# A change to a kernel

A Trainium2 kernel in raw Bass. Each change is traced through the code before it is run; then its result is given, and at the end why.

## The inputs

The reference program's inputs, by name, type and shape:

~~~text
x: float32 [2048, 256]
adj: int32 [2048, 2048]
L0_gnn_in_W: float32 [256, 256]
L0_gnn_in_b: float32 [256]
L0_gnn_out_W: float32 [256, 256]
L0_gnn_out_b: float32 [256]
L0_gnn_r_W: float32 [256, 768]
L0_gnn_r_b: float32 [256]
L0_gnn_z_W: float32 [256, 768]
L0_gnn_z_b: float32 [256]
L0_gnn_h_W: float32 [256, 768]
L0_gnn_h_b: float32 [256]
L0_gnn_o1_W: float32 [256, 256]
L0_gnn_o1_b: float32 [256]
L0_gnn_o2_W: float32 [256, 256]
L0_gnn_o2_b: float32 [256]
L1_gnn_w_self: float32 [256, 256]
L1_gnn_w_neigh: float32 [256, 256]
~~~

## The kernel

This version passes the check below. Parts that the changes do not touch are left out, as marked.

~~~python
from contextlib import ExitStack
import concourse.bass as bass
from concourse import mybir
ALU = mybir.AluOpType
ACT = mybir.ActivationFunctionType
AX = mybir.AxisListType
F32 = mybir.dt.float32
F16 = mybir.dt.float16
F8 = mybir.dt.float8e4
I32 = mybir.dt.int32
P = 128
N = 2048
D = 256
# ... lines 14 to 17 left out
CHUNKS = N // CHUNK
# ... lines 19 to 76 left out
def gnn_kernel(nc, x, adj, in_W, in_b, out_W, out_b, r_W, r_b, z_W, z_b, h_W, h_b,
               o1_W, o1_b, o2_W, o2_b, w_self, w_neigh, out):
    ctx = ExitStack()
    with ctx:
# ... lines 81 to 83 left out
        def sem(name):
            return ctx.enter_context(nc.semaphore(name))
# ... lines 86 to 151 left out
        x1 = late32[:, 4096:8192].rearrange("p (t d) -> p t d", d=D)
        h2 = late32[:, 8192:12288].rearrange("p (t d) -> p t d", d=D)
# ... lines 154 to 193 left out
        c_summed = sem("c_summed")
        c_ready = sem("c_ready")
        norms_ready = sem("norms_ready")
        h0_scaled = sem("h0_scaled")
        h0_dve = sem("h0_dve")
        h0_pool = sem("h0_pool")
        x_turned = sem("x_turned")
        state_first = sem("state_first")
        first_hi = sem("first_hi")
        first_split = sem("first_split")
        adj_cast = sem("adj_cast")
        adj_turned = sem("adj_turned")
        adj_t_ready = sem("adj_t_ready")
        cols_folded = sem("cols_folded")
        cols_summed = sem("cols_summed")
        deg_top_ready = sem("deg_top_ready")
        deg_top_spread = sem("deg_top_spread")
        diag_in = sem("diag_in")
        diag_out = sem("diag_out")
        deg_spread = sem("deg_spread")
        deg_ready = sem("deg_ready")
        u_scale_ready = sem("u_scale_ready")
        scales_ready = sem("scales_ready")
        sum0_done = sem("sum0_done")
        sum0_parked = sem("sum0_parked")
        uv0_hi = sem("uv0_hi")
        uv0_split = sem("uv0_split")
        pool_chain = sem("pool_chain")
        x_built = [sem(f"x_built{n}") for n in range(4)]
        done = {k: sem(f"done_{k}") for k in PRODUCT}
        p1_kept = sem("p1_kept")
        p5_kept = sem("p5_kept")
        u2_kept = sem("u2_kept")
        u3_kept = sem("u3_kept")
        c11_added = sem("c11_added")
        c12_added = sem("c12_added")
        c22_added = sem("c22_added")
        uv_hi = [sem(f"uv_hi{c}") for c in range(4)]
        uv_split = [sem(f"uv_split{c}") for c in range(4)]
        s_hi = sem("s_hi")
        s_split = sem("s_split")
        gate_summed = sem("gate_summed")
        gate_biased = sem("gate_biased")
        gate_on = sem("gate_on")
        rs_ready = sem("rs_ready")
        rs_hi = sem("rs_hi")
        rs_split = sem("rs_split")
        state_new = sem("state_new")
        base_copied = sem("base_copied")
        comb_dve = sem("comb_dve")
        turned = sem("turned")
        left_hi = sem("left_hi")
        left_split = sem("left_split")
        xr_loaded = sem("xr_loaded")
        head_loaded = sem("head_loaded")
        ones_ready = sem("ones_ready")
        xb_ready = sem("xb_ready")
        head_maxed = sem("head_maxed")
        head_max_summed = sem("head_max_summed")
        head_scaled = sem("head_scaled")
        head_turned = sem("head_turned")
        head_hi = sem("head_hi")
        head_split = sem("head_split")
        neigh_ready = sem("neigh_ready")
        final_hi = sem("final_hi")
        final_split = sem("final_split")
        o2_ready = sem("o2_ready")
        norm_ready = sem("norm_ready")
        h2t_hi = sem("h2t_hi")
        h2t_split = sem("h2t_split")
        wsum_summed = sem("wsum_summed")
        wsum_ready = sem("wsum_ready")
        th_summed = sem("th_summed")
        th_ready = sem("th_ready")
        o2_summed = sem("o2_summed")
        o2_taken = sem("o2_taken")
        h2_ready = sem("h2_ready")
        h2_turned = sem("h2_turned")
        h2col_ready = sem("h2col_ready")
        s_summed = sem("s_summed")
# ... lines 274 to 280 stand in the diff
        def tile_cols(base, b, e):
            return slice(base + 256 * b + e, base + 256 * b + 256, 2)
        def set_no(t, p, d):
            return 4 * (t - 1) + 2 * p + d
        def rows_of(src, c):
            return src[chunk_of(c), :].rearrange("(b p e) d -> p b e d", p=P, e=2)
        def moving(d, p, piece, t):
            if d == 0:
                return Xu8[:, p, piece, t // 2, :, t % 2]
            return Xv[:, p, t, piece, :]
        def gate_bank(pos, n):
            q, m = GATES[n]
            return bank[RZ_BANKS[pos % 2 if q != Z else 1 - pos % 2][m]]
        def early_sum(g):
            p, d, q, f = GROUPS0[g]
            return sums[p][:, 2 * q + f, :]
        def column_tile(n, p):
            return Xu8[:, p, n // HALF:n // HALF + 3:2, (n % HALF) // 2, :, n % 2]
        def x_piece(d, p, piece):
            if d == 0:
                return Xu[:, p, piece, :].rearrange("p (t n) -> p t n", t=HALF)
            return Xv[:, p, :, piece, :]
        def left_source(i):
            h, piece = LEFTS[i]
            src = scratch[:, COMB_SLOT[piece], :] if piece in COMBS else \
                bank[BASE_BANKS[BASES.index((h, piece))]]
            return src.rearrange("p (t n) -> p t n", n=P)
        FIRST_LEFT = [(0, 0, L11), (1, 0, L21), (0, 1, L12), (1, 1, L22)]
        block = ctx.enter_context(nc.Block())
        @block.sync
        def _(sp):
            for s, src in enumerate((in_W, out_W)):
                sp.dma_start(inw[:, s, :, :], src.rearrange("(k p) d -> p k d", p=P)).then_inc(in_w_loaded, 16)
            for q, src in enumerate((r_W, z_W, h_W)):
                sp.dma_start(wst[q], src.rearrange("(m p) k -> p m k", p=P)).then_inc(gate_w_loaded[q], 16)
            for i, src in enumerate((in_b, out_b, r_b, z_b, h_b, o1_b)):
                sp.dma_start(bias_rows[FT * i:FT * i + FT, :], src.rearrange("(m p) -> m p", p=P)).then_inc(biases_loaded, 16)
            for c in range(CHUNKS):
                for b in range(2):
                    sp.dma_start(xs[:, 4 * c + 2 * b:4 * c + 2 * b + 2, :], rows_of(x, c)[:, b]).then_inc(x_loaded[c], 16)
            rows = adj.rearrange("(b p e) n -> b e p n", p=P, e=2)
            for i, it in enumerate(ROWS):
                if i >= STAGING:
                    sp.wait_ge(adj_cast, i - STAGING + 1)
                sp.dma_start(a_in[:, i % STAGING, :], rows[it // 2, it % 2]).then_inc(adj_loaded[i % STAGING], 16)
            sp.wait_ge(done["P4"], 4 * (STEPS - 1))
            for w, src in enumerate((o1_W, w_self, o2_W, w_neigh)):
                sp.dma_start(head_n[:, w, :, :], src.rearrange("(g p) d -> p g d", p=P)).then_inc(head_loaded, 16)
            sp.dma_start(o2b_all, o2_b.rearrange("(a d) -> a d", a=1).broadcast_to([P, D])).then_inc(head_loaded, 16)
            for c in range(CHUNKS):
# ... lines 331 to 337 stand in the diff
            sp.wait_ge(stored, 16 * 2 * CHUNKS)
        @block.gpsimd
        def _(pool):
            nc.gpsimd.memset(ident[:, :], 0.0).then_inc(ident_zeroed, 1)
            nc.gpsimd.memset(ones16[:, :], 1.0)
            nc.gpsimd.memset(ones32[:, :], 1.0).then_inc(ones_ready, 1)
            pool.wait_ge(ident_zeroed, 1)
            nc.gpsimd.affine_select(out=ident[:, :], in_=ident[:, :], compare_op=ALU.not_equal, fill=1.0,
                                    base=0, pattern=[[-1, P]], channel_multiplier=1).then_inc(ident_ready, 1)
            pool.wait_ge(ident_ready, 1)
            nc.gpsimd.tensor_copy(ident16[:, :], ident[:, :]).then_inc(ident16_ready, 1)
            def diag_row(i):
                it = ROWS[i]
                pos = PER_CHUNK * ORDER.index(it // PER_CHUNK) + it % PER_CHUNK
                pool.wait_ge(adj_cast, i + 1)
                nc.gpsimd.tensor_scalar(deg[:, 0, tile_cols(0, it // 2, it % 2)], ident16[:, :],
                                        deg_col[:, pos:pos + 1], None, ALU.mult).then_inc(diag_in, 1)
            def diag_column(n):
                pool.wait_ge(cols_summed, COLUMNS.index(n) + 1)
                nc.gpsimd.tensor_scalar(deg[:, 1, tile_cols(0, n // 2, n % 2)], ident16[:, :],
                                        dcol2[:, n:n + 1], None, ALU.mult).then_inc(diag_out, 1)
            def first_norm(j):
                pool.wait_ge(norms_ready, 1)
                nc.gpsimd.tensor_scalar(xs[:, j, :], xs[:, j, :], mv[:, j, 0:1], rstd0[:, j:j + 1],
                                        ALU.subtract, ALU.mult).then_inc(h0_pool, 1)
            def build(kinds):
                p, d = 1, 1
                for k in kinds:
                    for i in range(HALF):
                        piece = [x_piece(d, p, j)[:, i, :] for j in range(7)]
                        if k == T1:
                            pool.wait_ge(sum0_done, 16)
                            ins = nc.gpsimd.tensor_tensor(piece[T1], piece[X12], piece[X11], ALU.subtract, saturate=False)
                        elif k == T3:
                            ins = nc.gpsimd.tensor_tensor(piece[T3], piece[X22], piece[X12], ALU.subtract, saturate=False)
                        elif k == T2:
                            pool.wait_ge(pool_chain, i + 1)
                            ins = nc.gpsimd.tensor_tensor(piece[T2], piece[T3], piece[X11], ALU.add, saturate=False)
                        else:
                            pool.wait_ge(pool_chain, HALF + i + 1)
                            ins = nc.gpsimd.tensor_tensor(piece[T4], piece[X21], piece[T2], ALU.subtract, saturate=False)
                        if k in (T3, T2):
                            ins.then_inc(pool_chain, 1)
                        elif i == HALF - 1:
                            ins.then_inc(x_built[2 * p + d], 1)
            def add_c22(n):
                pool.wait_ge(u3_kept, n + 1)
                nc.gpsimd.tensor_tensor(scratch[:, 2, :], scratch[:, 2, :], scratch[:, 3, :],
                                        ALU.add).then_inc(c22_added, 1)
            pool.wait_ge(ident16_ready, 1)
            first_norm(8)
            first_norm(9)
            pool.wait_ge(c_ready, 1)
            for i in range(TILES):
                diag_row(i)
            for n in COLUMNS:
                diag_column(n)
            pool.wait_ge(uv0_split, EARLY)
            pool.wait_ge(x_turned, 2 * CHUNKS)
            build((T3, T2, T4))
            for t in range(1, STEPS):
                for p in range(2):
                    for d in range(2):
                        add_c22(set_no(t, p, d))
                    if t == 1 and p == 0:
                        pool.wait_ge(gate_on, G * CHUNKS + 2)
                        build((T1,))
            pool.wait_ge(head_loaded, 16 * 5)
# ... lines 406 to 411 stand in the diff
                it = ROWS[i]
                t, j = it % HALF, it // HALF
                act.wait_ge(adj_loaded[i % STAGING], 16 * (i // STAGING + 1))
                c, k = it // PER_CHUNK, it % PER_CHUNK
                pos = PER_CHUNK * ORDER.index(c) + k
                nc.scalar.activation(Xv[:, :, t, j:j + 3:2, :].rearrange("p c i n -> p i c n"),
                                     a_in[:, i % STAGING, :].rearrange("p (i c n) -> p i c n", i=2, c=2),
                                     ACT.Copy, accum_out=deg_col[:, pos:pos + 1],
                                     saturate=False).then_inc(adj_cast, 1)
            def take_turned(q):
                b = TURN_W_BANKS[q]
                act.wait_ge(w_turned, q + 1)
                nc.scalar.activation(rwt[:, :, :, q * D:(q + 1) * D].rearrange("p s k (m n) -> p m (s k) n", m=FT),
                                     psum[:, b:b + 2, :].rearrange("p m (j n) -> p m j n", n=P),
                                     ACT.Copy).then_inc(rwt_ready, 1)
            def park_combined(q):
                act.wait_ge(w_combined, q + 1)
                for h in range(2):
                    ins = nc.scalar.activation(wc[q][h], bank[COMBINED_BANKS[q] + h], ACT.Copy)
                ins.then_inc(wc_parked, 1)
            def combined(q):
                act.wait_ge(sigma_ready, 1)
                act.wait_ge(wc_parked, q + 1)
                for h in range(2):
                    ins = nc.scalar.activation(W16[:, HI, q, 2 * h:2 * h + 2, :].rearrange("p k n -> p (k n)"),
                                               wc[q][h], ACT.Copy, scale=sigma[:, q:q + 1])
                ins.then_inc(wc_hi, 1)
            def own_weights(q):
                act.wait_ge(own_w_turned, q + 1)
                act.wait_ge(sigma_ready, 1)
                nc.scalar.activation(W16[:, HI, q, 4:6, :].rearrange("p k n -> p (k n)"), bank[OWN_W_BANKS[q]],
                                     ACT.Copy, scale=sigma[:, q:q + 1]).then_inc(own_w_hi, 1)
            def first_norm(first, final):
                act.wait_ge(norms_ready, 1)
                for j in range(first, final):
                    ins = nc.scalar.activation(xs[:, j, :], xs[:, j, :], ACT.Relu, bias=shift0[:, j:j + 1],
                                               scale=rstd0[:, j:j + 1])
                ins.then_inc(h0_scaled, 1)
            def take_biases():
                act.wait_ge(biases_turned, 1)
                nc.scalar.activation(biases[:, :], bank[1][:, 4 * UNITS:4 * UNITS + 6 * FT], ACT.Copy).then_inc(biases_ready, 1)
            def first_left(i):
                f, h, piece = FIRST_LEFT[i]
                act.wait_ge(h0_dve, h + 1)
                act.wait_ge(h0_scaled, h + 1)
                if h == 1:
                    act.wait_ge(h0_pool, 2)
                nc.scalar.activation(Lp[:, HI, piece, :, :], xs[:, HALF * h:HALF * h + HALF, f * P:(f + 1) * P],
                                     ACT.Relu).then_inc(first_hi, 1)
            def deg_taken(i):
                act.wait_ge(deg_spread, i + 1)
                nc.scalar.activation(deg[:, i % 2, chunk_of(ORDER[i // 2])], bank[DEG_BANKS[i]],
                                     ACT.Copy).then_inc(deg_ready, 1)
            def sum_column(n):
                act.wait_ge(cols_folded, COLUMNS.index(n) + 1)
                nc.scalar.activation(folded[:, n, :].bitcast(F8), folded[:, n, :].bitcast(F8), ACT.Copy,
                                     accum_out=dcol2[:, n:n + 1], saturate=False).then_inc(cols_summed, 1)
            def park_sum(g):
                act.wait_ge(sum0_done, g + 1)
                act.wait_ge(own_w_turned, 3)
                nc.scalar.activation(early_sum(g), bank[GROUP0_BANKS[g]], ACT.Copy).then_inc(sum0_parked, 1)
            def split_uv0(i):
                g = SPLITS0[i]
                p, d, q, f = GROUPS0[g]
                if g < EARLY:
                    act.wait_ge(sum0_parked, g + 1)
                    src = early_sum(g)
                else:
                    act.wait_ge(sum0_done, g + 1)
                    src = bank[GROUP0_BANKS[g]]
                if p == 1:
                    act.wait_ge(gate_summed, G * (1 if q == 1 else 2))
                nc.scalar.activation(uv[:, 4 * q + 2 * d + f, HI, :], src, ACT.Copy,
                                     scale=u_scale[:, 0:1]).then_inc(uv0_hi, 1)
            def keep(kind, slot, ready, what, n, free):
                act.wait_ge(done[kind], n + 1)
                if n >= 1:
                    act.wait_ge(free, n)
                nc.scalar.activation(scratch[:, slot, :], what, ACT.Copy).then_inc(ready, 1)
            def keep_p1(t, p, d):
# ... lines 492 to 691 left out
                sum_column(n)
            park_sum(6)
            act.wait_ge(u_scale_ready, 1)
            for i in range(4):
                split_uv0(i)
            park_sum(7)
            deg_taken(0)
            deg_taken(1)
            split_uv0(4)
            for i in range(2, 6):
                deg_taken(i)
            split_uv0(5)
            deg_taken(6)
            deg_taken(7)
            act.wait_ge(scales_ready, 1)
            split_state(0)
            split_uv0(6)
            split_uv0(7)
            chunk(0)
            chunk(1)
            for i in range(8, 16):
                split_uv0(i)
            chunk(2)
            chunk(3)
            finish_left(0)
            for t in range(1, STEPS):
                act.wait_ge(left_split, NT * t)
                keep_p1(t, 0, 0)
                split_uv(t, 0, 0, C11)
                keep_p5(t, 0, 0)
                keep_u2(t, 0, 0)
                split_uv(t, 0, 0, C12)
                keep_u3(t, 0, 0)
                split_uv(t, 0, 0, C22)
                keep_p1(t, 0, 1)
                split_uv(t, 0, 0, C21)
                keep_p5(t, 0, 1)
                keep_u2(t, 0, 1)
                split_uv(t, 0, 1, C12)
                keep_u3(t, 0, 1)
                split_uv(t, 0, 1, C22)
                split_uv(t, 0, 1, C11)
                split_uv(t, 0, 1, C21)
                chunk(CHUNKS * t)
                chunk(CHUNKS * t + 1)
                for d in range(2):
                    keep_p1(t, 1, d)
                    keep_p5(t, 1, d)
                    split_uv(t, 1, d, C11)
                    if d == 1 and t < STEPS - 1:
                        split_left(t, 0)
                        split_left(t, 1)
                    keep_u2(t, 1, d)
                    split_uv(t, 1, d, C12)
                    keep_u3(t, 1, d)
                    split_uv(t, 1, d, C22)
                    split_uv(t, 1, d, C21)
                chunk(CHUNKS * t + 2)
                chunk(CHUNKS * t + 3)
                if t < STEPS - 1:
                    finish_left(t)
            hidden_on(1)
            split_final(CHUNKS - 1)
            hidden_on(2)
            hidden_on(3)
            def normalise(c):
                act.wait_ge(norm_ready, c // 2 + 1)
                for j in range(4 * c, 4 * c + 4):
                    ins = nc.scalar.activation(h2[:, j, :], x1[:, j, :], ACT.Relu, bias=shift[:, j:j + 1],
                                               scale=rstd[:, j:j + 1])
                ins.then_inc(h2_ready, 1)
            def turned_h2(c):
                for f, b in enumerate(H2_BANKS[c]):
                    act.wait_ge(h2_turned, FT * c + f + 1)
                    nc.scalar.activation(h2t[:, HI, f, chunk_of(c)], bank[b], ACT.Copy,
                                         scale=HEAD_SCALE).then_inc(h2t_hi, 1)
            def park(c):
                act.wait_ge(h2col_ready, c // 2 + 1)
                for b in range(2 * c, 2 * c + 2):
                    act.wait_ge(self_summed, b + 1)
                    nc.scalar.activation(h2[:, 2 * b:2 * b + 2, :],
                                         bank[OWN_BANKS[b % 4]].rearrange("p (t d) -> p t d", d=D),
                                         ACT.Copy, scale=head_inv[:, SELF:SELF + 1]).then_inc(self_parked, 1)
            normalise(0)
            normalise(1)
            turned_h2(0)
            act.wait_ge(wsum_summed, 1)
            nc.scalar.activation(wsum_all, bank[3][:, 0:D], ACT.Copy).then_inc(wsum_ready, 1)
            turned_h2(1)
            normalise(2)
            normalise(3)
            park(0)
            turned_h2(2)
            turned_h2(3)
            for c in range(1, CHUNKS):
                park(c)
        @block.vector
        def _(dve):
            chain = [0]
            def link(ins):
                chain[0] += 1
                ins.then_inc(dve_chain, 1)
                dve.wait_ge(dve_chain, chain[0])
            def inverse_root(sl):
                nc.vector.tensor_scalar(half_v[:, sl], mv[:, sl, 1], EPS, -0.5, ALU.add, ALU.mult)
                link(nc.vector.tensor_scalar(tmp[:, sl], mv[:, sl, 1], EPS, None, ALU.add))
                link(nc.vector.tensor_scalar(rstd[:, sl].bitcast(I32), tmp[:, sl].bitcast(I32), 1, None,
                                             ALU.logical_shift_right))
                link(nc.vector.tensor_scalar(rstd[:, sl].bitcast(I32), rstd[:, sl].bitcast(I32), -1.0,
                                             float(RSQRT_GUESS), ALU.mult, ALU.add))
                for _ in range(3):
                    link(nc.vector.tensor_tensor(tmp[:, sl], rstd[:, sl], rstd[:, sl], ALU.mult))
                    link(nc.vector.tensor_tensor(tmp[:, sl], tmp[:, sl], half_v[:, sl], ALU.mult))
                    link(nc.vector.scalar_tensor_tensor(rstd[:, sl], tmp[:, sl], 1.5, rstd[:, sl],
                                                        ALU.add, ALU.mult))
            def power_of_two(dst, src, exponent):
                link(nc.vector.tensor_scalar(dst.bitcast(I32), src.bitcast(I32), EXP_MASK, None, ALU.bitwise_and))
                link(nc.vector.tensor_scalar(dst.bitcast(I32), dst.bitcast(I32), -1.0, (exponent + 254) * MANT,
                                             ALU.mult, ALU.add))
            def stats_of(c):
                dve.wait_ge(x_loaded[c], 16 * 2)
                if c >= 1:
                    dve.wait_ge(dve_chain, chain[0])
                for j in range(4):
                    ins = nc.vector.bn_stats(stats[:, j, :], xs[:, 4 * c + j, :])
                link(ins)
                for j in range(4):
                    ins = nc.vector.bn_aggr(mv[:, 4 * c + j, :], stats[:, j, :])
                link(ins)
            def gate_max(q):
                dve.wait_ge(gate_w_loaded[q], 16)
                nc.vector.tensor_reduce(wmax[:, q:q + 1], wst[q].rearrange("p m k -> p (m k)"), AX.X, ALU.max,
                                        apply_absolute_value=True).then_inc(w_maxed, 1)
            def low_combined(q):
                dve.wait_ge(wc_hi, q + 1)
                for h in range(2):
                    ins = nc.vector.scalar_tensor_tensor(W16[:, LO, q, 2 * h:2 * h + 2, :].rearrange("p k n -> p (k n)"),
                                                         wc[q][h], sigma[:, q:q + 1],
                                                         W16[:, HI, q, 2 * h:2 * h + 2, :].rearrange("p k n -> p (k n)"),
                                                         ALU.mult, ALU.subtract)
                ins.then_inc(wc_split, 1)
            def low_own(q):
                dve.wait_ge(own_w_hi, q + 1)
                nc.vector.scalar_tensor_tensor(W16[:, LO, q, 4:6, :].rearrange("p k n -> p (k n)"),
                                               bank[OWN_W_BANKS[q]], sigma[:, q:q + 1],
                                               W16[:, HI, q, 4:6, :].rearrange("p k n -> p (k n)"),
                                               ALU.mult, ALU.subtract).then_inc(own_w_split, 1)
            def first_low(i):
                f, h, piece = FIRST_LEFT[i]
                dve.wait_ge(first_hi, (1, 3, 2, 4)[i])
                nc.vector.scalar_tensor_tensor(Lp[:, LO, piece, :, :],
                                               xs[:, HALF * h:HALF * h + HALF, f * P:(f + 1) * P], 0.0,
                                               Lp[:, HI, piece, :, :], ALU.max, ALU.subtract).then_inc(first_split, 1)
            def first_state(i):
                c, f = divmod(i, FT)
                dve.wait_ge(x_turned, i + 1)
                nc.vector.tensor_scalar(state_t[:, f, chunk_of(c)].rearrange("p (b n e) -> p b e n", b=2, e=2),
                                        bank[X_BANKS[i % 2]].rearrange("p (b e n) -> p b e n", b=2, e=2),
                                        0.0, 1.0 / STATE_SCALE, ALU.max, ALU.mult).then_inc(state_first, 1)
            def take_adj(i):
                it = ROWS[i]
                I, b, e = it // HALF, (it // 2) % 4, it % 2
                dve.wait_ge(adj_turned, i + 1)
                first = 256 * (b % 2) + e
                nc.vector.tensor_copy(
                    Xu16[:, b // 2, 2 * I:2 * I + 2, :, first:first + 255:2].rearrange("p h b n -> p (h b) n"),
                    bank[RING[i % 3]].bitcast(F16).rearrange("p (k n) -> p k n", n=P)).then_inc(adj_t_ready, 1)
            def normalise0(c):
                for j in range(4 * c, 4 * c + 4):
                    ins = nc.vector.tensor_scalar(xs[:, j, :], xs[:, j, :], mv[:, j, 0:1], rstd0[:, j:j + 1],
                                                  ALU.subtract, ALU.mult)
                ins.then_inc(h0_dve, 1)
            def fold_columns(n):
                nc.vector.tensor_tensor(folded[:, n, :].bitcast(F8).rearrange("p (q n) -> p q n", q=2),
                                        column_tile(n, 0), column_tile(n, 1), ALU.add,
                                        saturate=False).then_inc(cols_folded, 1)
            dve.wait_ge(in_w_loaded, 16 * 2)
            nc.vector.tensor_reduce(wmax[:, 3:4], inw.rearrange("p s k n -> p (s k n)"), AX.X, ALU.max,
                                    apply_absolute_value=True).then_inc(w_maxed, 1)
# ... lines 871 to 881 left out
            inverse_root(slice(0, TILES))
# ... lines 883 to 894 left out
            nc.vector.tensor_scalar(sigma[:, :].bitcast(I32), sigma[:, :].bitcast(I32), -1.0, (14 + 254) * MANT,
                                    ALU.mult, ALU.add).then_inc(sigma_ready, 1)
# ... lines 897 to 958 left out
            def build(count):
                for d, p, k, i in BUILD[built[0]:built[0] + count]:
# ... lines 961 to 972 left out
                    elif k == T2:
                        dve.wait_ge(dve_chain, made[d, p, T3, i])
                        ins = nc.vector.tensor_tensor(piece[T2], piece[T3], piece[X11], ALU.add, saturate=False)
# ... lines 976 to 993 left out
            def add_c11(t, p, d):
# ... lines 995 to 997 left out
                nc.vector.tensor_tensor(scratch[:, 0, :], bank[SET_BANKS[d][2]], scratch[:, 0, :],
                                        ALU.add).then_inc(c11_added, 1)
            def add_c12(t, p, d):
# ... lines 1001 to 1003 left out
                nc.vector.tensor_tensor(scratch[:, 1, :], bank[SET_BANKS[d][1]], scratch[:, 1, :],
                                        ALU.add).then_inc(c12_added, 1)
# ... lines 1006 to 1020 left out
            def add_degrees(K, n):
# ... lines 1022 to 1026 left out
                link(nc.vector.scalar_tensor_tensor(b, deg[:, 0, cols], c_gate[:, u, 0:1], b, ALU.mult, ALU.add))
                nc.vector.scalar_tensor_tensor(b, deg[:, 1, cols], c_gate[:, u, 1:2], b,
                                               ALU.mult, ALU.add).then_inc(gate_biased, 1)
# ... lines 1030 to 1055 left out
            def combine_left(t, h, piece):
                base = 8 * t + 4 * h
                block = {k: bank[BASE_BANKS[BASES.index((h, k))]] for k in (L11, L12, L22, L21)}
                if piece == S1:
                    dve.wait_ge(base_copied, 4 * t + (1 if h == 0 else 4))
                    dve.wait_ge(turned, NB * t + (3 if h == 0 else 8))
                    if h == 0:
# ... lines 1063 to 1065 left out
                        ins = nc.vector.tensor_tensor(scratch[:, 0, :], block[L22], scratch[:, 3, :], ALU.add)
                    else:
                        dve.wait_ge(left_split, NT * t + 7)
                        ins = nc.vector.tensor_tensor(scratch[:, 0, :], block[L21], scratch[:, 0, :], ALU.add)
# ... lines 1070 to 1243 left out
                split_uv(t, 0, 1, C11)
                split_uv(t, 0, 1, C21)
                chunk(CHUNKS * t)
                chunk(CHUNKS * t + 1)
                between(len(BUILD))
                for d in range(2):
                    add_c11(t, 1, d)
                    split_uv(t, 1, d, C11)
                    if d == 1 and t < STEPS - 1:
                        split_left(t, 0)
                        split_left(t, 1)
                    add_c12(t, 1, d)
                    split_uv(t, 1, d, C12)
                    split_uv(t, 1, d, C22)
                    split_uv(t, 1, d, C21)
                chunk(CHUNKS * t + 2)
                chunk(CHUNKS * t + 3)
                if t < STEPS - 1:
                    finish_left(t)
            def first_layer(c):
                for j in range(2):
                    b = 2 * c + j
                    dve.wait_ge(xb_ready, 2 * b + 2)
                    dve.wait_ge(o2_summed, b + 1)
                    rows = slice(2 * b, 2 * b + 2)
                    nc.vector.tensor_tensor(x1[:, rows, :], bank[OUT_BANKS[b]].rearrange("p (t d) -> p t d", d=D),
                                            xr[:, rows, :], ALU.add).then_inc(o2_taken, 1)
                dve.wait_ge(o2_taken, 2 * c + 2)
                for j in range(4):
                    ins = nc.vector.bn_stats(stats[:, j, :], x1[:, 4 * c + j, :])
                link(ins)
                for j in range(4):
                    ins = nc.vector.bn_aggr(mv[:, 4 * c + j, :], stats[:, j, :])
                link(ins)
            def norms(pair):
                sl = slice(8 * pair, 8 * pair + 8)
                inverse_root(sl)
                nc.vector.scalar_tensor_tensor(shift[:, sl], mv[:, sl, 0], -1.0, rstd[:, sl],
                                               ALU.mult, ALU.mult).then_inc(norm_ready, 1)
            def split_column(i):
                dve.wait_ge(h2_ready, 2 * i + 2)
                cols = h2[:, 8 * i:8 * i + 8, 0].rearrange("p (k j) -> p k j", k=2)
                link(nc.vector.tensor_scalar(h2col[:, i, 0:2, :, 0], cols, HEAD_SCALE, None, ALU.mult))
                link(nc.vector.scalar_tensor_tensor(h2col[:, i, 0:2, :, 1], cols, HEAD_SCALE, h2col[:, i, 0:2, :, 0],
                                                    ALU.mult, ALU.subtract))
                link(nc.vector.tensor_tensor(h2sum[:, :], cols[:, 0, :], cols[:, 1, :], ALU.add))
                link(nc.vector.tensor_scalar(h2col[:, i, 2, :, 0], h2sum[:, :], HEAD_SCALE, None, ALU.mult))
                nc.vector.tensor_scalar(h2col[:, i, 3, :, :], h2col[:, i, 1, :, :], -1.0, None, ALU.mult)
                nc.vector.scalar_tensor_tensor(h2col[:, i, 2, :, 1], h2sum[:, :], HEAD_SCALE, h2col[:, i, 2, :, 0],
                                               ALU.mult, ALU.subtract).then_inc(h2col_ready, 1)
            def split_h2(c):
                for f, b in enumerate(H2_BANKS[c]):
                    dve.wait_ge(h2t_hi, FT * c + f + 1)
                    nc.vector.scalar_tensor_tensor(h2t[:, LO, f, chunk_of(c)], bank[b], HEAD_SCALE,
                                                   h2t[:, HI, f, chunk_of(c)],
                                                   ALU.mult, ALU.subtract).then_inc(h2t_split, 1)
            split_final(CHUNKS - 1)
            first_layer(0)
            first_layer(1)
            norms(0)
            first_layer(2)
            split_column(0)
            first_layer(3)
            norms(1)
            split_h2(0)
            split_h2(1)
            split_column(1)
            split_h2(2)
            split_h2(3)
            nc.vector.tensor_scalar(deg_col[:, :], deg_col[:, :], 0.0, 1.0 / HEAD_SCALE, ALU.is_gt, ALU.mult)
            dve.wait_ge(s_summed, 1)
            link(nc.vector.tensor_reduce(s_col[:, :], bank[3][:, 0:2 * TILES].rearrange("p (t s) -> p t s", s=2),
                                         AX.X, ALU.add))
            link(nc.vector.tensor_tensor(s_col[:, :], s_col[:, :], deg_col[:, :], ALU.mult))
            dve.wait_ge(wsum_ready, 1)
            flat = "p t d -> p (t d)"
            def add_neighbours(b):
                dve.wait_ge(self_parked, b + 1)
                for n in (2 * b, 2 * b + 1):
                    ins = nc.vector.scalar_tensor_tensor(h2[:, n, :], wsum_all, s_col[:, n:n + 1], h2[:, n, :],
# ... lines 1324 to 1336 stand in the diff
            def turn_w(q):
                pe.wait_ge(gate_w_loaded[q], 16)
                if q == 2:
                    pe.wait_ge(rwt_ready, 1)
                for m in range(FT):
                    for k in range(4):
                        last = nc.tensor.transpose(bank[TURN_W_BANKS[q] + m][:, k * P:(k + 1) * P],
                                                   wst[q][:, m, k * P:(k + 1) * P], ident[:, :])
                last.then_inc(w_turned, 1)
            def turn_own_w(q):
                pe.wait_ge(wc_parked, 2 if q == 0 else 3)
                for k in range(FT):
                    for m in range(FT):
                        last = nc.tensor.transpose(bank[OWN_W_BANKS[q]][:, k * D + m * P:k * D + (m + 1) * P],
                                                   wst[q][:, m, (4 + k) * P:(5 + k) * P], ident[:, :])
                last.then_inc(own_w_turned, 1)
            def combine(q):
                pe.wait_ge(rwt_ready, q + 1)
                if q == 2:
                    pe.wait_ge(wc_parked, 1)
                for i in range(4):
                    s, kt = divmod(i, FT)
                    b = COMBINED_BANKS[q] + i // 2
                    for k in range(FT):
                        last = mm(bank[b][:, (i % 2) * D:(i % 2 + 1) * D], inw[:, s, k, kt * P:(kt + 1) * P],
                                  rwt[:, s, k, q * D:(q + 1) * D], start=(k == 0), stop=(k == FT - 1))
                last.then_inc(w_combined, 1)
            def bias_sums():
                pe.wait_ge(biases_ready, 1)
                for u in range(UNITS):
                    for s in range(2):
                        for k in range(FT):
                            last = mm(bank[1][:, 2 * u + s:2 * u + s + 1], rwt[:, s, k, u * P:(u + 1) * P],
                                      bcol[:, s, k:k + 1], start=(k == 0), stop=(k == FT - 1))
                last.then_inc(c_summed, 1)
            def turn_x(i):
                c, f = divmod(i, FT)
                if c == 0:
                    pe.wait_ge(h0_dve, 1)
                elif c == 1:
                    pe.wait_ge(h0_scaled, 1)
                elif c == 2:
                    pe.wait_ge(h0_pool, 2)
                    pe.wait_ge(h0_scaled, 2)
                else:
                    pe.wait_ge(h0_dve, 2)
                if i >= 2:
                    pe.wait_ge(state_first, i - 1)
                else:
                    pe.wait_ge(own_w_split, 3)
                for j in range(4):
                    last = nc.tensor.transpose(bank[X_BANKS[i % 2]][:, j * P:(j + 1) * P],
                                               xs[:, 4 * c + j, f * P:(f + 1) * P], ident[:, :])
                last.then_inc(x_turned, 1)
            def turn_adj(i):
                it = ROWS[i]
                t, j = it % HALF, it // HALF
                pe.wait_ge(adj_cast, i + 1)
                if i >= 3:
                    pe.wait_ge(adj_t_ready, i - 2)
                for k in range(8):
                    last = nc.tensor.transpose(bank[RING[i % 3]].bitcast(F16)[:, k * P:(k + 1) * P],
                                               Xv16[:, (k % 4) // 2, t, 2 * (k // 4) + j, (k % 2) * P:(k % 2 + 1) * P],
                                               ident16[:, :])
                last.then_inc(adj_turned, 1)
            def group0(g, first, final):
                p, d, q, f = GROUPS0[g]
                b = GROUP0_BANKS[g]
                for i in range(first, final):
                    j, t, part = i // 16, i // 2 % 8, i % 2
                    if g < 2 and i % 16 == 0:
                        pe.wait_ge(first_split, ((1, 2), (3, 4))[g][j])
                    left = (L11 if j == 0 else L12) if f == 0 else (L21 if j == 0 else L22)
                    last = mm(bank[b], Lp[:, part, left, t, :], moving(d, p, 2 * q + j, t),
                              start=(i == 0), stop=(i == 31))
                if final == 32:
                    last.then_inc(sum0_done, 1)
            def whole_group0(g):
                if g in (0, 1):
                    pe.wait_ge(sigma_ready if g == 0 else c_ready, 1)
# ... lines 1417 to 1724 left out
            def turn_h2(c):
                pe.wait_ge(h2_ready, c + 1)
                for f, b in enumerate(H2_BANKS[c]):
# ... lines 1728 to 1731 left out
                    for j in range(4):
                        last = nc.tensor.transpose(bank[b][:, j * P:(j + 1) * P],
                                                   h2[:, 4 * c + j, f * P:(f + 1) * P], ident[:, :])
# ... lines 1735 to 1805 left out
~~~

## The check

Each version is built for the chip and then run in the instruction-level simulator with its race detector on. The run must end, and the outputs must be finite and agree with the reference within bounds. A version can fail by a data race, a semaphore race, a deadlock, NaN or inf, wrong values, a read of memory that it has not written, or a refusal by the build. The simulator fills memory that was never written with NaN and refuses most reads of bytes that still belong to an earlier tile. The race detector takes semaphore waits and drains, with what follows from them, as order. Queue order serves between TensorE's matmuls and transposes, except in the row-tile case below; on another engine it does not order a compute instruction's write after an earlier compute instruction's read, whatever the distance. It also counts as data races, when nothing orders them, two engines on one PSUM bank and 32-partition quadrant, reads included; two matmuls from different row tiles of one tiling mode into one bank and quadrant; and two Pool instructions in which different Q7 cores both read or both write the same 16 partitions, the cores being counted from each operand's start partition. A wait on an engine's compute instruction covers its earlier compute instructions. Most reads of SBUF or PSUM bytes last written under another tensor's name are refused, padding included.

## Change 1, to the kernel above

~~~diff
--- before.py
+++ after.py
@@ -274,7 +274,8 @@
         self_summed = sem("self_summed")
         self_parked = sem("self_parked")
         both_added = sem("both_added")
-        out_ready = sem("out_ready")
+        out_even = sem("out_even")
+        out_odd = sem("out_odd")
         stored = sem("stored")
         def chunk_of(c):
             return slice(c * CHUNK, (c + 1) * CHUNK)
@@ -331,7 +332,7 @@
                 sp.dma_start(xr[:, 4 * c:4 * c + 4, :].rearrange("p (b e) d -> p b e d", e=2),
                              rows_of(x, ORDER[c])).then_inc(xr_loaded, 16)
             for b in range(2 * CHUNKS):
-                sp.wait_ge(out_ready, b + 1)
+                sp.wait_ge(out_odd if b % 2 else out_even, b // 2 + 1)
                 first = ORDER[b // 2] * CHUNK + (b % 2) * 256
                 sp.dma_start(out[first:first + 256, :].rearrange("(p e) d -> p e d", e=2),
                              x1[:, 2 * b:2 * b + 2, :]).then_inc(stored, 16)
@@ -406,6 +407,12 @@
             pool.wait_ge(xr_loaded, 16 * CHUNKS)
             for t in range(TILES):
                 nc.gpsimd.tensor_tensor(xr[:, t, :], xr[:, t, :], o2b_all, ALU.add).then_inc(xb_ready, 1)
+            flat = "p t d -> p (t d)"
+            for b in range(0, 2 * CHUNKS, 2):
+                rows = slice(2 * b, 2 * b + 2)
+                pool.wait_ge(both_added, b + 1)
+                nc.gpsimd.scalar_tensor_tensor(x1[:, rows, :].rearrange(flat), h2[:, rows, :].rearrange(flat), 0.0,
+                                               x1[:, rows, :].rearrange(flat), ALU.max, ALU.add).then_inc(out_even, 1)
         @block.scalar
         def _(act):
             def cast(i):
@@ -1324,13 +1331,14 @@
                                                          ALU.mult, ALU.add)
                 ins.then_inc(both_added, 1)
             add_neighbours(0)
-            for b in range(2 * CHUNKS):
+            for b in range(1, 2 * CHUNKS, 2):
+                add_neighbours(b)
                 if b + 1 < 2 * CHUNKS:
                     add_neighbours(b + 1)
                 dve.wait_ge(both_added, b + 1)
                 rows = slice(2 * b, 2 * b + 2)
                 nc.vector.scalar_tensor_tensor(x1[:, rows, :].rearrange(flat), h2[:, rows, :].rearrange(flat), 0.0,
-                                               x1[:, rows, :].rearrange(flat), ALU.max, ALU.add).then_inc(out_ready, 1)
+                                               x1[:, rows, :].rearrange(flat), ALU.max, ALU.add).then_inc(out_odd, 1)
         @block.tensor
         def _(pe):
             mm = nc.tensor.matmul
~~~

### Trace

1. Hunks in diff order.
- Semaphores: `out_ready` goes; `out_even` and `out_odd` come in, a net gain of one.
- SP store loop: the wait becomes `out_odd if b % 2 else out_even` at `b // 2 + 1`; the stored slices of `x1` are unchanged.
- Pool tail: after the `xb_ready` loop, a loop over b = 0, 2, 4, 6 waits on `both_added` and runs `scalar_tensor_tensor` over `h2` and `x1`, incrementing `out_even`.
- DVE tail: the loop runs b = 1, 3, 5, 7, calls `add_neighbours(b)` and then `add_neighbours(b + 1)`, and increments `out_odd`.

2. Semaphore budget and names. The Trainium skill gives 256 hardware semaphores per NeuronCore, of which some are reserved. The printed names with their lists come to under that, though some declarations are left out; a rise of one is small. Every printed use of `out_ready` is replaced: the declaration, the SP wait and the DVE increment. Whether an unprinted line still uses it cannot be seen. `flat` is defined in Pool's function before use, and in DVE's function before `add_neighbours`.

3. Constants. `rows = slice(2 * b, 2 * b + 2)` gives 512 elements per partition. `x1` is `late32[:, 4096:8192]` with d = 256, so 16 row tiles; b = 7 uses 14:16. That gives CHUNKS = 4 (four row tiles per chunk), 2 * CHUNKS = 8 blocks.

4. DVE loop by hand. Before the loop, `add_neighbours(0)` makes `both_added` 1.
- b = 1: `add_neighbours(1)`, `add_neighbours(2)` bring it to 3; the wait is for 2; rows 2:4 are finished; `out_odd` = 1.
- b = 3: blocks 3 and 4 bring it to 5; the wait is for 4; `out_odd` = 2.
- b = 5: blocks 5 and 6 bring it to 7; the wait is for 6.
- b = 7: block 7 brings it to 8; `b + 1 < 8` is false; the wait is for 8; `out_odd` = 4.

Is any block added twice or missed? The sequence is 0, 1, 2, ..., 7, each once and in the old order.

5. Waits lost with the even DVE iterations: `both_added` at 1, 3, 5, 7. They served DVE's own reads of `h2` blocks 0, 2, 4, 6. Those reads move to Pool, which takes `pool.wait_ge(both_added, b + 1)` with 1, 3, 5, 7. Remaining DVE reads of odd blocks keep 2, 4, 6, 8. Increments come only from DVE, in queue order, and the first n are exactly blocks 0 to n-1. No other increment can satisfy a wait, so the mapping of count to block is single-valued.

6. SP loop by hand. b = 0 waits `out_even` 1 (Pool block 0); b = 1 waits `out_odd` 1 (DVE block 1); b = 2 waits `out_even` 2 (Pool block 2); b = 3 waits `out_odd` 2; b = 6 waits `out_even` 4; b = 7 waits `out_odd` 4. Could a single counter have been met by the wrong engine? With two, each has one incrementing engine, so each value names one block. The final `stored` wait for 16 * 8 matches eight DMAs.

7. Pool read of `h2` against its writers. ACT writes it in `park(c)` and increments `self_parked`; DVE waits `dve.wait_ge(self_parked, b + 1)`, rewrites rows `2 * b, 2 * b + 1`, and the second instruction increments `both_added`. The first of the pair is covered because a wait on an engine's compute instruction covers its earlier compute instructions. Pool block 2 reads `h2` rows 4 and 5 after count 3, which includes block 2. Concurrent DVE work at that moment is on block 3 or later, rows 6 and up: disjoint. Nothing later rewrites `h2` rows 4 and 5 in printed lines, so Pool's read meets no later write.

8. Pool read and write of `x1`. The value was written by DVE in `first_layer`, all before `add_neighbours`, so `both_added` covers it. The readers of these rows before Pool's write are ACT's `normalise`, and DVE's `bn_stats`. Can Pool overwrite `x1` while ACT still reads it? `normalise(0)` to `normalise(3)` precede or surround `park`: the ACT order prints `normalise(2)`, `normalise(3)`, then `park(0)`. `self_parked` from `park(0)` therefore follows all normalise instructions; DVE waits on it, then increments `both_added`, then Pool starts. That chain closes the write-after-read. DVE's `bn_stats` reads are closed by `link` and by `both_added`.

9. In-place operands. Pool writes `x1` rows that it reads in the same instruction, with identical patterns, element for element, as DVE did. Different blocks touch disjoint rows, so no Pool instruction depends on a previous one in this loop. The Trainium skill warns that Q7 cores do not wait for one another between Pool instructions; here every operand covers partitions 0 to 127 from start partition 0, so core k stays on its own 16 partitions.

10. Pool's earlier accesses in the same bytes. `late32` looks like a view over storage that other phases used, and its definition is left out. Could Pool's own earlier `build` reads race with its new `x1` write, given that queue order does not order that? The `xb_ready` increments come after the builds; DVE's `first_layer` waits `xb_ready` up to 16 before it writes `x1`, and Pool then waits on `both_added` from later DVE instructions. The loop through DVE orders it. `xr` is read by DVE's `first_layer` and never by the new code.

11. Progress. Does Pool block something DVE needs? All 16 `xb_ready` increments are issued before Pool's first new wait, and the last requirement is `xb_ready` 16 at b = 7. `add_neighbours` waits for ACT and PE, none of which waits on `out_even` in printed lines. No cycle is formed; the old loop had the same DVE adds without waiting on Pool.

12. Legality. Both tensor inputs and the output are `late32` slices in SBUF, so the Trainium skill's ban on GpSimd with a PSUM operand does not bite. The dtype is fp32 and the scalar is an immediate 0.0. Is `scalar_tensor_tensor` itself accepted on `nc.gpsimd`? No printed Pool line uses it; Pool does run `tensor_scalar` with two operations and `tensor_tensor`. The Trainium skill does not say that this form is refused or supported there. This remains the one open risk.

13. Values. `max(h2, 0) + x1` is the same formula on either engine. Contention for the shared read interface costs time only.

14. Weighing. The dataflow, the counts and the reuse orders all close. The riskiest access is Pool's in-place write of `x1` against ACT's normalise reads, closed by `dve.wait_ge(self_parked, b + 1)` ahead of the `both_added` increments. The leftover doubt is a build refusal of the Pool instruction, which no printed fact supports. The forecast is a pass.

Verdict before the run: it passes the check (chance of passing: 82 in 100).

### Result

The version was refused by the build.

~~~text
ValueError: I-317: Engine Pool is invalid for TensorScalarPtr instruction. Must be DVE. A scalar_tensor_tensor runs only on the Vector engine (DVE), and the compiler refuses the program. Use nc.vector.scalar_tensor_tensor
  line 1811, in kernel: gnn_kernel(nc, *args, out)
  line 340, in gnn_kernel: @block.gpsimd
  line 414, in _: nc.gpsimd.scalar_tensor_tensor(x1[:, rows, :].rearrange(flat), h2[:, rows, :].rearrange(flat), 0.0,
~~~

## Trying a fix

Step 12 left the instruction open. I-317 settles it at line 414, in block line 340: Pool cannot run `scalar_tensor_tensor`. Repair: Pool needs `tensor_scalar` max on `h2`, then `tensor_tensor` addition into `x1`, with its own semaphore between, as `build` orders `T3` and `T2` through `pool_chain`; DVE keeps odd blocks unchanged.

~~~diff
--- before.py
+++ after.py
@@ -277,4 +277,5 @@
         out_even = sem("out_even")
         out_odd = sem("out_odd")
+        h2_floored = sem("h2_floored")
         stored = sem("stored")
         def chunk_of(c):
@@ -412,6 +413,9 @@
                 rows = slice(2 * b, 2 * b + 2)
                 pool.wait_ge(both_added, b + 1)
-                nc.gpsimd.scalar_tensor_tensor(x1[:, rows, :].rearrange(flat), h2[:, rows, :].rearrange(flat), 0.0,
-                                               x1[:, rows, :].rearrange(flat), ALU.max, ALU.add).then_inc(out_even, 1)
+                nc.gpsimd.tensor_scalar(h2[:, rows, :].rearrange(flat), h2[:, rows, :].rearrange(flat), 0.0, None,
+                                        ALU.max).then_inc(h2_floored, 1)
+                pool.wait_ge(h2_floored, b // 2 + 1)
+                nc.gpsimd.tensor_tensor(x1[:, rows, :].rearrange(flat), h2[:, rows, :].rearrange(flat),
+                                        x1[:, rows, :].rearrange(flat), ALU.add).then_inc(out_even, 1)
         @block.scalar
         def _(act):
~~~

Both replacement forms already run on Pool in printed lines, and max followed by add gives the same formula. `h2_floored` reaches 1 to 4 and is waited for at each count. The new write to `h2` comes after `both_added`, and no printed line reads those rows later. One more semaphore is a small cost. What remains is a left-out reader of `h2`, or a race that the build refusal hid. Chance of passing: 88 in 100.

The patched version passed the check.

The pass confirms that `tensor_scalar` and `tensor_tensor` are accepted on Pool here, and the simulator found no race or wrong value in the patched version, which was not run on a chip. The patch cures the fault and keeps the even blocks on Pool. It gives up the single fused instruction and overwrites even `h2` blocks in place. Whether the wait on `h2_floored` is needed was not tested alone. One printed line does read the even `h2` rows after the new write: the patch's own `nc.gpsimd.tensor_tensor`, behind that wait.

## Why change 1 failed

The deciding rule comes from the message: a `scalar_tensor_tensor` runs only on the Vector engine. Neither shapes, memory nor semaphore counts matter; the instruction is refused on Pool whatever its operands. In the kernel before the change the same `max`-then-`add` over all eight blocks was issued as `nc.vector.scalar_tensor_tensor`, and that choice of engine protected it.

The trace in hindsight. Step 12 met the right question: "Is `scalar_tensor_tensor` itself accepted on `nc.gpsimd`?" It noted that no printed Pool line uses the form, then step 14 set the doubt aside because "no printed fact supports" a refusal. No printed fact supported acceptance either. The Pool code of the kernel before the change prints `memset`, `affine_select`, `tensor_copy`, `tensor_scalar` and `tensor_tensor`, while every `scalar_tensor_tensor` printed there is on `nc.vector`. That was a warning, though not proof. Two-operation `tensor_scalar` on Pool did not vouch for the other instruction.

Step 8 says the normalise instructions "precede or surround" `park`; in the printed order all four precede it, as its next clause says. Step 7 says that once `both_added` is 3 the concurrent DVE work is on block 3 or later; in the changed loop DVE first finishes block 1, reading `h2` rows 2 and 3 and writing `x1` rows 2 and 3, which are still disjoint from Pool's rows 4 and 5.

The counts recheck: eight blocks, `both_added` ending at 8, and four increments each for `out_even` and `out_odd`. The refused version never ran, so its steps on order were not tested directly. The patched version keeps those counts and the waits on `both_added`, and its pass agrees with them.

To carry over. When a change moves an instruction from `nc.vector` to `nc.gpsimd`, check that this exact instruction is allowed on Pool before tracing waits: `scalar_tensor_tensor` is Vector-only, although `tensor_scalar` and `tensor_tensor` are used on Pool.
